# A change to a kernel

A Trainium2 kernel in raw Bass. Each change is traced through the code before it is run; then its result is given, and at the end why.

## The inputs

From the reference program:

~~~python
kernel_name = 'mk_decoder_preln_d1_seqx_r8_a13c59'
~~~

The reference program's inputs, by name, type and shape:

~~~text
x: float32 [4, 256, 256]
itok_BxS_13_99985: int32 [4, 256]
ctx_2048: float32 [4, 256, 256]
L0_attn_wq_codes: float32 [256, 2048]
L0_attn_wq_scales: float32 [8, 2048]
L0_attn_bq: float32 [2048]
L0_attn_wk_codes: float32 [256, 2048]
L0_attn_wk_scales: float32 [8, 2048]
L0_attn_bk: float32 [2048]
L0_attn_wv_codes: float32 [256, 2048]
L0_attn_wv_scales: float32 [8, 2048]
L0_attn_bv: float32 [2048]
L0_attn_wo_codes: float32 [2048, 256]
L0_attn_wo_scales: float32 [64, 256]
L0_attn_bo: float32 [256]
L0_ffn_router_w: float32 [32, 256]
L0_ffn_bias: float32 [32]
L0_ffn_w_gate: float32 [32, 256, 128]
L0_ffn_w_up: float32 [32, 256, 128]
L0_ffn_w_down: float32 [32, 128, 256]
L0_ffn_sw_gate: float32 [256, 128]
L0_ffn_sw_up: float32 [256, 128]
L0_ffn_sw_down: float32 [128, 256]
~~~

## The kernel

This version passes the check below. Parts that the changes do not touch are left out, as marked.

~~~python
from contextlib import ExitStack
import concourse.bass as bass
from concourse import mybir
F32 = mybir.dt.float32
F32R = mybir.dt.float32r
F16 = mybir.dt.float16
BF16 = mybir.dt.bfloat16
U32 = mybir.dt.uint32
I32 = mybir.dt.int32
ALU = mybir.AluOpType
ACT = mybir.ActivationFunctionType
AX = mybir.AxisListType
P = 128
T = 1024
D = 256
NT = T // P
KT = D // P
B, S = 4, 256
H, HD = 16, 128
FEAT = H * HD
QB = 32
G = H // 2
PAIRS = 2 * B
SCALE = float(HD) ** -0.5
EPS = 1e-5
NROUTE = 4
VOCAB = 12500
HALF = 512
NH = T // HALF
HT = NT // NH
SEGS = T // NH // P + NROUTE - 1
WAIT_ROWS, WAIT_COPY = 6, 10
WAIT_LAST, WAIT_RANKS = 6, 7
PARTS = 4
NSEG = NH * SEGS
NE, TOPK, FI = 32, 4, 128
SLOTS = 128
TILES = (T * TOPK + NE * (SLOTS - 1)) // SLOTS + 1
STEPS = 8
USED, LAST = TILES - 1, STEPS - 1
TRIPS = TILES // STEPS
PACK = 4
AHEAD_FROM = 3 * STEPS
RING_AT = {6: 2, 10: 3, 14: 4, 18: 5}
AHEAD_AT = {j: n for n, j in enumerate((7, 8, 9, 11, 12, 13, 15, 16, 17, 19))}
ROWS = T * TOPK // SLOTS
ROW_TRIPS = ROWS // STEPS
LAST_AT, NEED_AT = 20, 22
HOT = NT // 2
assert TRIPS * STEPS == TILES == 64 and STEPS == 2 * PACK
CH = TOPK * NT
EW = 3 * D
Q, K, V, W = 0, 1, 2, 3
H0, VC, H1, WC = 0, 1, 2, 3
def wait(eng, sem, value):
    if isinstance(value, int) and value <= 0:
        return
    eng.wait_ge(sem, value)
def apart(eng):
    eng.nop(nofuse=True)
LAST_SUMS = [(0, 0), (0, 1), (1, 0), (1, 1), (0, 2), (0, 3), (1, 2), (1, 3)]
LAST_ORDER = [(0, 0), (0, 1), (1, 0), (1, 1), (0, 2), (0, 3), (1, 2), (1, 3)]
def slot_tiles(first, last):
    if last:
        return [[("qk", Q, 1, 0), ("w", W, 0, 0)],
                [("qk", K, 1, 0), ("w", W, 0, 1)],
                [("qk", Q, 1, 1), ("v", V, 0, 0)],
                [("v", V, 0, 1), None],
                [("qk", K, 1, 1), ("v", V, 0, 2)],
                [("v", V, 0, 3), None],
                [None, ("w", W, 1, 0)],
                [("w", W, 1, 1), ("w", W, 0, 2), ("w", W, 0, 3), ("w", W, 1, 2), ("w", W, 1, 3)]]
    s = [[("qk", Q, 1, 0), ("w", W, 0, 0)],
         [("qk", K, 1, 0), ("w", W, 0, 1)],
         [("qk", Q, 1, 1), ("v", V, 0, 0)],
         [("v", V, 0, 1), ("w", W, 0, 2)],
         [("v", V, 0, 2), ("qk", K, 1, 1)],
         [("v", V, 0, 3), ("w", W, 0, 3)],
         [("next", Q, 0, 0), ("next", K, 0, 0)],
         [("next", Q, 0, 1), ("next", K, 0, 1)]]
    def tile(t):
        if first and t[0] == "w":
            return ("ctx", None, 0, t[3])
        return t
    return [[tile(t) for t in slot] for slot in s]
PREP_SLOTS = {1: H0, 5: VC, 6: H1, 7: WC}
FIRST_PREP_SLOTS = {3: H0, 5: VC, 6: H1, 7: WC}
WARM, WARM_AGAIN = 20, 7
TURN, ATTEND = 2, 3
DRAIN = ATTEND
PRO_TILES = [("next", Q, 0, 0), ("next", K, 0, 0), ("next", Q, 0, 1), ("next", K, 0, 1)]
class Plan:
    def __init__(self, g):
        self.g = g
        self.first = isinstance(g, int) and g == 0
        self.last = isinstance(g, int) and g == G - 1
        self.slots = slot_tiles(self.first, self.last)
        n = 0
        self.tiles = []
        start = 4 + 16 * g
        for i, slot in enumerate(self.slots):
            for place, t in enumerate(slot):
                if t is not None:
# ... lines 104 to 157 left out
def decoder_layer(nc, a, out):
    ctx = ExitStack()
    with ctx:
        def sb(name, shape, dt=F32):
            return ctx.enter_context(nc.sbuf_tensor(name, shape, dt))
        def sem(name):
            return ctx.enter_context(nc.semaphore(name))
# ... lines 165 to 188 left out
        dest = sb("dest", [P, NT], I32)
# ... lines 190 to 195 left out
        before = sb("before", [P, P], BF16)
# ... lines 197 to 288 left out
        row_of = later("row_of", [TILES, 2])
        xT_all = nc.alloc_sbuf_tensor_at("xT_all", [P, KT, (ROWS + 1) * SLOTS], F32, offset=rows_at)
        rows_end = rows_at + KT * (ROWS + 1) * SLOTS * 4
        assert cursor[0] <= rows_end
        cursor[0] = rows_end
        score_at = cursor[0]
        score = later("score", [P, NT, NE])
        hot = later("hot", [P, 2, NE, TOPK, HOT], F16)
        work = later("work", [P, NE, TOPK, HOT])
        slot_f = later("slot_f", [P, CH])
        extra_e = later("extra_e", [P, NE])
        extra = later("extra", [P, CH])
        y_f = later("y_f", [P, 2, TOPK, HOT])
        gain = later("gain", [P, NT, TOPK])
        ordered, factor = tab[:, :, 0:TOPK], tab[:, :, TOPK:]
        unsorted = later("unsorted", [P, NT, 8])
        y_slot = later("y_slot", [P, NT, TOPK], I32)
        y_kt = later("y_kt", [P, TOPK, NT])
        last_of = later("last_of", [TOPK * NT, 1])
        need_f = later("need_f", [1, TOPK])
        need = later("need", [1, TOPK], I32)
        same = later("same", [P, NT, TOPK, TOPK])
        gsum = later("gsum", [P, NT])
        source = later("source", [P, ROWS], I32)
        column_of = later("column_of", [1, TILES], I32)
        offset_of = later("offset_of", [1, TILES], I32)
        xT = later("xT", [P, 4, KT, SLOTS])
        ysb = later("ysb", [P, STEPS, D])
        xg = x_in
        shared = prob[:, :, :, :].rearrange("p a q k -> p (a q k)").rearrange("p (t d) -> p t d", t=NT)
        gact = x_in[:, 0:2, :]
        gm = prob[:, 0:2, :, :].rearrange("p a q k -> p a (q k)")[:, :, 0:D]
        gu_hi = pT_hi[:, 0, :, :]
        gu_lo = pT_hi[:, 1, :, :]
        ON_VECTOR, ON_TENSOR = (0, 1, 2, 4, 6), (3, 5, 7)
        EARLY, LATE = ON_VECTOR[:3], ON_VECTOR[3:]
        combine_order = [(t, k) for k in range(TOPK - 1) for t in EARLY] + [(t, 0) for t in LATE]
        combine_order += [(t, TOPK - 1) for t in EARLY] + [(t, k) for k in range(1, TOPK) for t in LATE]
        combined = {t: combine_order.index((t, TOPK - 1)) + 1 for t in ON_VECTOR}
        tensor_order = [(3, 0), (3, 1), (3, 2), (5, 0), (5, 1), (5, 2), (3, 3), (7, 0), (7, 1), (7, 2), (5, 3), (7, 3)]
        out_order = (0, 1, 3, 2, 5, 4, 7, 6)
        diag_order = [(t, k) for t in ON_TENSOR for k in range(TOPK)]
        PER = len(ON_TENSOR) * TOPK // 2
        assert PER * P * 4 <= NT * NE * 4 + 2 * (NE * TOPK * HOT * 4)
        diags = [sb("diag0", [P, PER, P]), nc.alloc_sbuf_tensor_at("diag1", [P, PER, P], F32, offset=score_at)]
        zeros = sb("zeros", [1, P], BF16)
        tok_id = sb("tok_id", [P, CH], F16)
        d_x = [sem(f"d_x{half}") for half in range(2)]
        d_b, d_bo, d_tok, d_cw = sem("d_b"), sem("d_bo"), sem("d_tok"), sem("d_cw")
        d_w = [sem(f"d_w{c}") for c in range(4)]
        d_out = sem("d_out")
        p_const = sem("p_const")
        p_kind = sem("p_kind")
        p_own, p_bounds, p_dest, p_seg, p_root = sem("p_own"), sem("p_bounds"), sem("p_dest"), sem("p_seg"), sem("p_root")
        t_rank, v_rank, v_sorted = sem("t_rank"), sem("v_rank"), sem("v_sorted")
        d_xs = [sem(f"d_xs{half}") for half in range(NH)]
        d_xa = [sem(f"d_xa{t}") for t in range(NT)]
        d_x2, d_xt = sem("d_x2"), sem("d_xt")
        a_copy, t_turn, t_tab = sem("a_copy"), sem("t_turn"), sem("t_tab")
        p_rows = sem("p_rows")
        p_many = sem("p_many")
        p_wm, p_q = sem("p_wm"), sem("p_q")
        a_wh = sem("a_wh")
        p_wl = sem("p_wl")
        v_ln = sem("v_ln")
        a_sd = sem("a_sd")
        t_ln, a_ln, v_lnlo = sem("t_ln"), sem("a_ln"), sem("v_lnlo")
        t_b, v_b = sem("t_b"), sem("v_b")
        t_sc = sem("t_sc")
        v_max = sem("v_max")
        a_exp = sem("a_exp")
        v_ri, v_p = sem("v_ri"), sem("v_p")
        t_pT, a_pT, v_pT = sem("t_pT"), sem("a_pT"), sem("v_pT")
        t_o, a_o, v_o = sem("t_o"), sem("a_o"), sem("v_o")
        t_j = sem("t_j")
        a_qk, v_qk = sem("a_qk"), sem("v_qk")
        a_v, v_v = sem("a_v"), sem("v_v")
        v_w = sem("v_w")
        a_c, v_c = sem("a_c"), sem("v_c")
        t_z, a_z = sem("t_z"), sem("a_z")
        v_t = sem("v_t")
        a_g, v_g = sem("a_g"), sem("v_g")
        t_y, v_y = sem("t_y"), sem("v_y")
        d_r, d_sw, d_h = sem("d_r"), sem("d_sw"), sem("d_h")
        d_m = sem("d_m")
        t_rw, v_rw = sem("t_rw"), sem("v_rw")
        a_hf, v_hf = sem("a_hf"), sem("v_hf")
        t_r, a_r, v_r = sem("t_r"), sem("a_r"), sem("v_r")
        t_gu, a_s, v_h = sem("t_gu"), sem("a_s"), sem("v_h")
        t_hT, a_hT, t_dn = sem("t_hT"), sem("a_hT"), sem("t_dn")
        v_sh, y_out = sem("v_sh"), sem("y_out")
        t_x, v_x = sem("t_x"), sem("v_x")
        d_g = [sem(f"d_g{u}") for u in range(STEPS)]
        d_y = [sem(f"d_y{u}") for u in range(STEPS)]
        d_spare = sem("d_spare")
        d_yg = [[sem(f"d_yg{t}_{i}") for i in range(TOPK - 1)] for t in range(NT)]
        v_own = sem("v_own")
        v_cmb = sem("v_cmb")
        v_diag, t_cmb, a_cmb = sem("v_diag"), sem("t_cmb"), sem("a_cmb")
        a_sh, a_row, v_slot, y_done = sem("a_sh"), sem("a_row"), sem("v_slot"), sem("y_done")
        S_SORTED, S_TAB, S_LAST, S_MOST, S_NEED = 1, 2, 3, 4, 5
        bX, bG, bH, bY = bank[0:2], bank[2:4], bank[4:6], bank[6:8]
        SH = NT
        DEEP = ROWS
        def gate_bank(j):
            return bG[j % 2] if j < DEEP else bank[(j + 2) % 4]
        def ring(j):
            return j % 2 if j < DEEP else j % 4
        def used_by(j):
            return SH + (j - 2 if j < DEEP + 2 else j - 4) + 1
        def shared_bank(n):
            return bank[2 + n % 3][:, 0:2 * FI]
        xs_dram = nc.dram_tensor("xs_dram", (T, D), F32, kind="Internal").ap()
        x2_dram = nc.dram_tensor("x2_dram", (T, D + 2 * TOPK), F32, kind="Internal").ap()
        h_dram = nc.dram_tensor("h_dram", (T, D), F32, kind="Internal").ap()
        y_dram = nc.dram_tensor("y_dram", (TILES * SLOTS, D), F32, kind="Internal").ap()
        x_rows = a["x"].rearrange("b s d -> (b s) d").rearrange("(t p) d -> p t d", p=P)
        out_rows = out.rearrange("b s d -> (b s) d").rearrange("(t p) d -> p t d", p=P)
        codes = [a[f"w{n}_codes"].rearrange("(p t) n -> p t n", p=P) for n in "qkv"]
        scales = [a[f"w{n}_scales"] for n in "qkv"]
        wo_codes = a["wo_codes"].rearrange("(h p) n -> p h n", p=P)
        def load_chunk(eng, c, g, parts=(Q, K), what=("codes", "scales")):
            def spread(rows):
                times = P // rows.shape[0]
                return rows.unsqueeze(1).to_broadcast([rows.shape[0], times, rows.shape[1]])
            if c in (H0, H1):
                col = g * (2 * HD) + (0 if c == H0 else HD)
                for m in parts:
                    j = (Q, K).index(m)
                    if "codes" in what:
                        eng.dma_start(st_c[c][:, KT * j:KT * j + KT, :], codes[m][:, :, bass.ds(col, HD)]).then_inc(d_w[c], 16)
                    if "scales" in what:
                        eng.dma_start(st_s[c][:, j, :], spread(scales[m][:, bass.ds(col, HD)])).then_inc(d_w[c], 16)
            elif c == VC:
                col = g * (2 * HD)
                dst_c = st_c[c][:, :, :].rearrange("p (t n) e -> p t (n e)", t=KT)
                dst_s = st_s[c][:, 0:2, :].rearrange("p n e -> p (n e)")
                eng.dma_start(dst_c, codes[V][:, :, bass.ds(col, 2 * HD)]).then_inc(d_w[c], 16)
                eng.dma_start(dst_s, spread(scales[V][:, bass.ds(col, 2 * HD)])).then_inc(d_w[c], 16)
            else:
                dst_c = st_c[c][:, :, :].rearrange("p (h n) e -> p h (n e)", h=2)
                dst_s = st_s[c][:, :, :].rearrange("p (h n) e -> p h (n e)", h=2)
                eng.dma_start(dst_c, wo_codes[:, bass.ds(g * 2, 2), :]).then_inc(d_w[c], 16)
                for hp in range(2):
                    eng.dma_start(dst_s[:, hp, :],
                                  spread(a["wo_scales"][bass.ds(g * 8 + hp * 4, 4), :])).then_inc(d_w[c], 16)
        DMAS = {H0: 4, VC: 2, H1: 4, WC: 3}
        LN_KINDS = [(n, half) for n in range(3) for half in range(NH)]
        POWER = [(1, 1), (2, 1)]
        BY_POOL = (2, 0)
        def ln_steps(n, half):
            return 2 * HT + 1 + (0 if (n, half) == BY_POOL else (4 if (n, half) in POWER else 5) + HT)
        def ln_done(n, half):
            return sum(ln_steps(*kind) for kind in LN_KINDS[:LN_KINDS.index((n, half)) + 1])
        def ln_start(n, half):
            return ln_done(n, half) - ln_steps(n, half)
        def ln_ready(eng, n, half, count):
            if (n, half) == BY_POOL:
                eng.wait_ge(p_rows, count)
            else:
                eng.wait_ge(v_ln, ln_done(n, half) - HT + count)
        def ln_root(pool, n, half):
            pool.wait_ge(v_ln, ln_start(n, half) + 2 * HT + 1)
            hs = slice(half * HT, (half + 1) * HT)
            pool.tensor_tensor(rstd[:, hs], var[:, hs], minus_half[:, hs], ALU.pow).then_inc(p_root, 1)
        R_MEMBER, R_PLACED = 1, 3
        R_SOURCE, R_TILE, R_TABLE = R_PLACED + PARTS, R_PLACED + PARTS + 1, R_PLACED + PARTS + 2
# ... lines 456 to 462 stand in the diff
        TURN_AT = bank[4:6]
        def y_at(n):
            return ENDS[half_of(n)][n % SEGS % 2][:, 0:D]
        def half_of(n):
            return n // SEGS
        def word(n):
            return n + n // SEGS
        PIECES = 16
        block = ctx.enter_context(nc.Block())
        @block.sync
        def _(sp):
            def load_x(eng, half):
                ts = slice(half * HT, (half + 1) * HT)
                eng.dma_start(x_in[:, ts, :], x_rows[:, ts, :]).then_inc(d_x[half], 16)
            load_x(sp, 0)
            load_chunk(sp, H0, 0, (Q, K), ("codes",))
            sp.wait_ge(d_x[0], 16)
            load_x(sp, 1)
            load_chunk(sp, H1, 0)
            load_chunk(sp, VC, 0)
            sp.dma_start(cw[:, :, :, :], a["ctx"].rearrange("e (t p) d -> p e t d", p=P)).then_inc(d_cw, 16)
            for c, n in ((H0, 1), (H1, 2), (VC, 3)):
                sp.wait_ge(p_wl, n)
                load_chunk(sp, c, 1)
            load_chunk(sp, WC, 0)
            sp.dma_start(bo_b[:, :], a["bo"].unsqueeze(0).to_broadcast([P, D])).then_inc(d_bo, 16)
            sp.dma_start(tok[:, :], a["tok"].rearrange("b s -> (b s)").rearrange("(t p) -> p t", p=P),
                         allow_slow_non_contiguous=True).then_inc(d_tok, 16)
            sp.dma_start(rw_rows[:, :], a["router_w"]).then_inc(d_r, 16)
            sp.dma_start(rb[:, :], a["bias"].unsqueeze(0).to_broadcast([P, NE])).then_inc(d_r, 16)
            sp.dma_start(sgu[:, :, 0, :], a["sw_gate"].rearrange("(t p) i -> p t i", p=P)).then_inc(d_sw, 16)
            sp.dma_start(sgu[:, :, 1, :], a["sw_up"].rearrange("(t p) i -> p t i", p=P)).then_inc(d_sw, 16)
            sp.dma_start(sdn[:, :], a["sw_down"]).then_inc(d_sw, 16)
            def reload(g, chunks):
                for c in chunks:
                    sp.wait_ge(p_wl, g * 4 + 3 + {H0: 1, VC: 2, H1: 3, WC: 4}[c])
                    load_chunk(sp, c, g + (1 if c == WC else 2))
            reload(0, (H0, VC, H1, WC))
            with sp.Fori(1, G - 2) as g:
                reload(g, (H0, VC, H1, WC))
            reload(G - 2, (WC,))
            spare = y_dram.rearrange("(n r) d -> n r d", r=T)
            for n in range(TILES * SLOTS // T):
                sp.dma_start(spare[n], a["x"].rearrange("b s d -> (b s) d")).then_inc(d_spare, 16)
            for half in range(NH):
                sp.wait_ge(d_xs[half], 16 * HT)
                for t in range(half * HT, (half + 1) * HT):
                    sp.dma_start(x_acc[:, t, :], xs_dram.rearrange("(t p) d -> t p d", p=P)[t]).then_inc(d_xa[t], 16)
            sp.wait_ge(v_w, 4 * G + 1)
            sp.wait_ge(p_seg, 1)
            EB = NE // 4
            for q in range(4):
                es = slice(q * EB, (q + 1) * EB)
                gate = a["w_gate"][es, :, :].rearrange("e (t p) i -> p e t i", p=P)
# ... lines 517 to 534 left out
            def store(it, last=False):
                first = isinstance(it, int) and it == 0
                for u in range(LAST if last else STEPS):
                    if isinstance(it, int) and it == 1 and u == 6:
                        sp.wait_ge(v_slot, S_TAB)
                        sp.wait_ge(v_sh, NT)
                        sp.dma_start(x2_dram.rearrange("(t p) d -> p t d", p=P), x_all[:, :, :]).then_inc(d_x2, 16)
                    sp.wait_ge(y_out, it * STEPS + u + 1)
                    sp.dma_start(y_dram[bass.ds((it * STEPS + u) * SLOTS, SLOTS), :], ysb[:, u, :]).then_inc(d_y[u], 16)
# ... lines 544 to 564 left out
        def _(pool):
# ... lines 566 to 635 left out
            def places():
# ... lines 637 to 649 left out
                for half in range(NH):
                    hs = slice(half * HT, (half + 1) * HT)
                    ins = pool.tensor_scalar(dest[:, hs], spot_1[:, hs], float(half * HALF), None, ALU.add)
# ... lines 653 to 671 left out
                own(pool.tensor_tensor(past_high[:, :, :], slot_of[:, :, 0:SEGS], sorted_b[:, :, 1:], ALU.add))
                pool.tensor_scalar(past_low[:, :, :], past_low[:, :, :], 0.0, None, ALU.is_ge)
                own(pool.tensor_scalar(past_high[:, :, :], past_high[:, :, :], 0.0, None, ALU.is_lt))
                pool.tensor_tensor(seg_mask[:, :, :], past_low[:, :, :], past_high[:, :, :], ALU.mult).then_inc(p_seg, 1)
            def scatter(half):
                pool.wait_ge(p_dest, 1)
                for t in range(half * HT, (half + 1) * HT):
                    if t % 2 == 0:
                        pool.wait_ge(v_w, Plan(G - 1).w_done_count(t // 2, True))
                    pool.indirect_dma_start(out=xs_dram, out_offset=bass.IndirectOffsetOnAxis(ap=dest[:, t:t + 1], axis=0),
                                            in_=x_acc[:, t, :], in_offset=None).then_inc(d_xs[half], 16)
            def constants():
                pool.iota(steps_of[:, :], pattern=[[SLOTS, NT]], base=0, channel_multiplier=0,
                          allow_small_or_imprecise_dtypes=True).then_inc(p_const, 1)
                pool.iota(tile_no[:, :], pattern=[[0, 1]], base=0, channel_multiplier=1,
                          allow_small_or_imprecise_dtypes=True).then_inc(p_const, 1)
                pool.iota(tile_at[:, :], pattern=[[0, 1]], base=0, channel_multiplier=SLOTS,
                          allow_small_or_imprecise_dtypes=True).then_inc(p_const, 1)
                pool.memset(ones_f[:, :], 1.0).then_inc(p_const, 1)
                pool.iota(tok_id[:, :].rearrange("p (h k t) -> p h k t", h=2, k=TOPK), pattern=[[P * HOT, 2], [0, TOPK], [P, HOT]],
                          base=-T, channel_multiplier=1, allow_small_or_imprecise_dtypes=True).then_inc(p_const, 1)
                pool.memset(ones[:, :], 1.0).then_inc(p_const, 1)
                pool.wait_ge(p_const, 9)
                pool.affine_select(out=before[:, :], in_=ones[:, :], compare_op=ALU.is_gt, fill=0.0,
                                   base=0, pattern=[[1, P]], channel_multiplier=-1).then_inc(p_const, 1)
            def body(pl):
                g = pl.g
                if pl.last:
                    places()
                for c in ((WC,) if pl.last else (H0, VC, H1, WC)):
                    ahead = 0 if c == WC else 1
                    prep(c, pl.weights(c, ahead), (g + ahead) * (16 * DMAS[c]) + 16 * DMAS[c], H0 if pl.last else c)
                    if pl.first and c == H0:
                        add_bias()
                    if pl.first and c == WC:
                        constants()
                        kinds()
                if pl.last:
                    scatter(0)
                    segments()
            for g in range(G):
                body(Plan(g))
            scatter(1)
            ln_root(pool, 1, 1)
            for n in range(PIECES):
                wait(pool, t_z, min(n + 1, NSEG))
                some = SLOTS // PIECES
                pool.iota(iota_s[:, n * some:(n + 1) * some, :], pattern=[[1, some], [0, CH]], base=n * some, channel_multiplier=0,
                          allow_small_or_imprecise_dtypes=True).then_inc(p_many, 1)
                if n == SEGS + 1:
                    ln_pool(pool, 2, 0)
            ln_root(pool, 2, 1)
            pool.wait_ge(d_h, 32)
# ... lines 725 to 736 stand in the diff
            apart(pool)
            needed = [pool.value_load(need[0:1, k:k + 1], min_val=1, max_val=TILES) for k in range(TOPK)]
            pool.wait_ge(d_xt, 16 * NT)
            own(pool.tensor_scalar(y_slot[:, :, :], ordered, -1.0, None, ALU.mult))
            for n, (t, k) in enumerate(gather_order):
                if k == 2:
                    pool.wait_ge(t_x, ROWS)
                if k == 3:
# ... lines 745 to 750 stand in the diff
        def ln_vector(dve, n, half, src):
            base = ln_start(n, half)
            tiles = range(half * HT, (half + 1) * HT)
            hs = slice(half * HT, (half + 1) * HT)
            def statistics(some=tiles):
                for t in some:
                    if n == 1:
                        dve.wait_ge(d_xa[t], 16)
                    dve.bn_stats(bn[:, t, :], src[:, t, :]).then_inc(v_ln, 1)
            def variances():
                for i, t in enumerate(tiles):
                    dve.wait_ge(v_ln, base + i + 1)
                    dve.bn_aggr(mv[:, t, :], bn[:, t, :]).then_inc(v_ln, 1)
                dve.wait_ge(v_ln, base + 2 * HT)
                dve.tensor_scalar(var[:, hs], mv[:, hs, 1], EPS, None, ALU.add).then_inc(v_ln, 1)
            def reciprocals():
                k = base + 2 * HT + 1
                if (n, half) in POWER:
                    dve.wait_ge(p_root, POWER.index((n, half)) + 1)
                else:
                    dve.wait_ge(a_sd, 2 * n + half + 1)
                    k += 1
                    dve.reciprocal(rstd[:, hs], sd[:, hs]).then_inc(v_ln, 1)
                    dve.wait_ge(v_ln, k)
                dve.tensor_tensor(nt1[:, hs], rstd[:, hs], rstd[:, hs], ALU.mult).then_inc(v_ln, 1)
                dve.wait_ge(v_ln, k + 1)
                dve.tensor_tensor(nt1[:, hs], nt1[:, hs], var[:, hs], ALU.mult).then_inc(v_ln, 1)
                dve.wait_ge(v_ln, k + 2)
                dve.tensor_scalar(nt1[:, hs], nt1[:, hs], -0.5, 1.5, ALU.mult, ALU.add).then_inc(v_ln, 1)
                dve.wait_ge(v_ln, k + 3)
                dve.tensor_tensor(rstd[:, hs], rstd[:, hs], nt1[:, hs], ALU.mult).then_inc(v_ln, 1)
                dve.wait_ge(v_ln, k + 4)
            def rows(some=tiles):
                for t in some:
                    o, i = h_row[:, t, :], src[:, t, :]
                    if n == 0:
                        o, i = o.rearrange("p (k c) -> p k c", k=KT), i.rearrange("p (c k) -> p k c", k=KT)
                    dve.tensor_scalar(o, i, mv[:, t, 0:1], rstd[:, t:t + 1],
                                      ALU.subtract, ALU.mult).then_inc(v_ln, 1)
            return statistics, variances, reciprocals, rows
        def ln_scalar(act, n, half):
            act.wait_ge(v_ln, ln_start(n, half) + 2 * HT + 1)
            hs = slice(half * HT, (half + 1) * HT)
            act.activation(sd[:, hs], var[:, hs], ACT.Sqrt).then_inc(a_sd, 1)
        def fetch_table(act, function, at=0):
            act.activation(table[:, at:at + 1], zeros[:, 0:1], function)
        def ln_tensor(pe, n, half, banks):
            for kt in range(KT):
                for i in range(HT):
                    t = half * HT + i
                    ln_ready(pe, n, half, i + 1)
                    mm = pe.transpose(banks[kt][:, i * P:i * P + P], h_row[:, t, kt * P:kt * P + P], ident[:, :])
                mm.then_inc(t_ln, 1)
# ... lines 804 to 823 left out
        def _(pe):
# ... lines 825 to 975 left out
            def kind_part(c, n, kt):
                e = pe.snap(at[word(n) % STEPS], min_val=0, max_val=(NROUTE - 1) * KT * D)
                return c[:, :, :, :].rearrange("p e k d -> p (e k d)")[:, bass.ds(e + kt * D, D)]
# ... lines 979 to 1027 left out
            def gate_up(o, e, xT_of):
                for kt in range(KT):
                    w = sgu[:, kt, :, :].rearrange("p a i -> p (a i)") if e is None else \
                        moe_w[:, :, :].rearrange("p e m -> p (e m)")[:, bass.ds(e + kt * 2 * FI, 2 * FI)]
# ... lines 1032 to 1035 left out
            def down(n, e):
                w = moe_w[:, :, :].rearrange("p e m -> p (e m)")[:, bass.ds(e + 2 * D, D)]
# ... lines 1038 to 1135 left out
            def row_turn(j, u, it):
                wait(pe, d_g[u], it * 16 + 16)
# ... lines 1138 to 1164 left out
                            pe.wait_ge(v_slot, S_SORTED)
                            pe.transpose(bX[0][0:TOPK * NT, D:D + P], y_kt[:, :, :].rearrange("p k t -> p (k t)"),
                                         ident[:, :]).then_inc(t_tab, 1)
                        if j == NEED_AT:
                            pe.transpose(bX[0][0:1, D:D + TOPK * NT], last_of[:, :], ident[0:TOPK * NT, 0:TOPK * NT]).then_inc(t_tab, 1)
                        wait(pe, v_h, j - 1 + SH)
                        gate_up(bG[u % 2][:, 0:2 * FI], expert(j), lambda kt: xT[:, u % 2, kt, :])
                    if j == 0:
                        shared_down(SH - 1)
                    if not (first and u < 1) and u < steps + 1:
                        wait(pe, v_h, j + SH)
                        wait(pe, a_hT, j - 2 + SH)
                        hidden_turn(u - 1 + STEPS, (u - 1) % 2)
                    if not (first and u < 2):
                        wait(pe, a_hT, j - 1 + SH)
                        if first and u == 2:
                            pe.wait_ge(a_sh, SH)
                        wait(pe, y_out, 0 if first and u < 4 else j - 3)
                        down(j - 2, expert(j - 2))
            pe.wait_ge(v_r, R_TABLE)
            load_experts(0, 0)
            load_experts(1, PACK)
            shared_turn(SH - 3)
            row_turn(0, 0, 0)
            shared_down(SH - 3)
            shared_turn(SH - 2)
            pe.wait_ge(d_m, 16 * 20)
            for it in range(ROW_TRIPS - 1):
                trip(it, STEPS, False)
            trip(ROW_TRIPS - 1, STEPS - 1, False)
            for j in range(DEEP, USED + 4):
                if j < USED:
                    wait(pe, v_x, j + 1)
                    wait(pe, v_h, used_by(j))
                    if j == DEEP + 2:
                        wait(pe, a_row, ROWS)
                    gate_up(gate_bank(j)[:, 0:2 * FI], expert(j), lambda kt: xT[:, ring(j), kt, :])
                if DEEP < j < USED + 2:
                    wait(pe, v_h, SH + j - 2 + 1)
                    wait(pe, a_hT, SH + j - 4 + 1)
                    hidden_turn(j - 2, ring(j - 2))
                if j == DEEP:
                    wait(pe, a_hT, SH + j - 2 + 1)
                    wait(pe, y_out, j - 3)
                    down(j - 2, expert(j - 2))
                if j > DEEP + 2:
                    wait(pe, a_hT, SH + j - 4 + 1)
                    wait(pe, y_out, j - 5)
                    down(j - 4, expert(j - 4))
            pe.wait_ge(v_diag, len(diag_order))
            for t, k in tensor_order:
                n = diag_order.index((t, k))
                if k != 1:
                    pe.wait_ge(d_yg[t][place_of(k)], 32 if k == 0 else 16)
                into = bank[ON_TENSOR.index(t)][:, 0:D]
                pe.matmul(into, diags[n // PER][:, n % PER, :], home(k)[:, t, :], start=k == 0, stop=False, skip_group_check=True)
                if k == TOPK - 1:
                    pe.wait_ge(d_xt, 16 * NT)
                    pe.matmul(into, ident[:, :], x_acc[:, t, :], start=False, stop=True, skip_group_check=True).then_inc(t_cmb, 1)
        @block.scalar
        def _(act):
            load_chunk(act, H0, 0, (Q, K), ("scales",))
            def weights_high(c, count, into):
                wait(act, p_wm, count)
                act.copy(w_hi[into][:, :, :], st_c[c][:, :, :]).then_inc(a_wh, 1)
            ln_scalar(act, 0, 0)
            weights_high(H0, 1, H0)
            ln_high(act, 0, 0, FIRST[0])
            ln_scalar(act, 0, 1)
            act.wait_ge(p_const, 2)
            fetch_table(act, ACT.Exp)
            act.wait_ge(v_b, 1)
            def proj_high(pl, t, number, pos):
                kind, m, hp, n = t
                src = bJ[pos % 2]
                if kind == "w":
                    return
                wait(act, t_j, number + 1)
                if kind == "ctx":
                    act.copy(cT_hi[:, n, :, :].rearrange("p a b -> p (a b)"), src[:, :]).then_inc(a_c, 1)
                    return
                if kind == "v":
                    if n == 0:
                        wait(act, t_o, pl.pair(0))
                    act.copy(v_hi[:, 2 * n:2 * n + 2, :, :].rearrange("p t h d -> p (t h d)"), src[:, :]).then_inc(a_v, 1)
                    return
                g_h = 0 if pl is None else (pl.g + (1 if kind == "next" else 0)) * 2 + hp
                if n == 0 and pl is not None:
                    wait(act, t_sc, pl.pair(B) if kind == "next" else pl.pair(0))
                apart(act)
                act.activation(qk_hi[:, hp, m, n * HALF:(n + 1) * HALF], src[:, :], ACT.Identity,
                               bias=b_col[:, bass.ds(g_h + m * H, 1)]).then_inc(a_qk, 1)
            def exponentials(pl, i):
                p = pl.pair(i)
                wait(act, v_max, p + 1)
                wait(act, t_pT, p - 3 if not (pl.first and i < 4) else 0)
                for qt in range(2):
                    ex = act.activation(prob[:, i % 4, qt, :], bS[i % 2][:, qt * S:(qt + 1) * S], ACT.Exp,
                                        bias=nmax[:, i % 2, qt:qt + 1], scale=-1.0,
                                        accum_out=rsum[:, i % 2, qt:qt + 1])
                ex.then_inc(a_exp, 1)
            for pos, t in enumerate(PRO_TILES):
                if pos == 2:
                    ln_high(act, 0, 1, FIRST[1])
                    weights_high(H1, 2, H1)
                    exponentials(Plan(0), 0)
                proj_high(None, t, pos, pos)
            weights_high(VC, 3, VC)
            def prob_high(pl, j):
                wait(act, t_pT, pl.pair(j) + 1)
                wait(act, t_o, pl.pair(j) - 1 if not (pl.first and j < 2) else 0)
                act.copy(pT_hi[:, j % 2, :, :].rearrange("p a b -> p (a b)"), bP[j % 2][:, :]).then_inc(a_pT, 1)
            def heads_high(pl, j):
                hp, b = pl.pair_of(j)
# ... lines 1279 to 1283 left out
                act.activation(oT_hi[:, hp, b * S:(b + 1) * S], bO[j % 2][:, 0:S], ACT.Identity,
                               bias=b_col[:, bass.ds(head, 1)]).then_inc(a_o, 1)
# ... lines 1286 to 1325 left out
            def segment_copy(n):
# ... lines 1327 to 1331 left out
                act.copy(h_seg[:, n % 2, :], hT_tiles[:, :, :, :, :].rearrange("p t l k s -> p (t l k s)")[:, bass.ds(at, 2 * KT * P)]).then_inc(a_copy, 1)
# ... lines 1333 to 1447 left out
        def _(dve):
# ... lines 1449 to 1462 left out
            def proj_low(pl, t, number, pos, final=False):
# ... lines 1464 to 1480 left out
                else:
                    wait(dve, a_qk, pos + 1 if pl is None else pl.qk_count(t))
                    g_h = 0 if pl is None else (pl.g + (1 if kind == "next" else 0)) * 2 + hp
                    dve.scalar_tensor_tensor(out=qk_lo[:, hp, m, n * HALF:(n + 1) * HALF], in0=src[:, :],
                                             scalar=b_col[:, bass.ds(g_h + m * H, 1)],
# ... lines 1486 to 1509 left out
            def heads_low(pl, j):
# ... lines 1511 to 1513 left out
                dve.scalar_tensor_tensor(out=oT_lo[:, hp, b * S:(b + 1) * S], in0=bO[j % 2][:, 0:S],
                                         scalar=b_col[:, bass.ds(head, 1)], in1=oT_hi[:, hp, b * S:(b + 1) * S],
# ... lines 1516 to 1570 left out
            def routed_sum(n):
# ... lines 1572 to 1574 left out
                here = x_all[:, :, :].rearrange("p t d -> p (t d)")[:, bass.ds(row, D)]
# ... lines 1576 to 1740 left out
            def tile_copy(j, u, rows):
                wait(dve, a_row, rows)
                wait(dve, t_gu, used_by(j))
                dve.tensor_copy(xT[:, ring(j), :, :],
                                xT_all[:, :, bass.ds(row_of_tile(j), SLOTS)]).then_inc(v_x, 1)
# ... lines 1746 to 1780 left out
                                            y_f[:, half, :, :].rearrange("p k t -> p t k"), -1.0, None, ALU.mult)
                own(ins)
            def order(first):
                for t in range(first, first + HT):
                    ins = dve.max(tab[:, t, :], unsorted[:, t, :])
                own(ins)
            def last_slots():
                dve.wait_ge(t_tab, 1)
                dve.tensor_reduce(last_of[:, :], bX[0][0:TOPK * NT, D:D + P], AX.X, ALU.max).then_inc(v_slot, 1)
            def tiles_needed():
                dve.wait_ge(t_tab, 2)
                dve.tensor_reduce(need_f[:, :], bX[0][0:1, D:D + TOPK * NT].rearrange("p (k t) -> p k t", k=TOPK),
                                  AX.X, ALU.max).then_inc(v_slot, 1)
                dve.wait_ge(v_slot, S_MOST)
                own(dve.tensor_copy(need[:, :], need_f[:, :]))
                own(dve.tensor_scalar(need[:, :], need[:, :], 7, None, ALU.logical_shift_right))
                dve.tensor_scalar(need[:, :], need[:, :], 1, None, ALU.add).then_inc(v_slot, 1)
            def add_shared(t):
                dve.wait_ge(a_sh, t + 1)
                dve.tensor_tensor(x_acc[:, t, :], shared[:, t, :], x_acc[:, t, :], ALU.add).then_inc(v_sh, 1)
            def trip(it, rows, last, beside, behind={}):
                steps = LAST if last else STEPS
                for u in range(steps):
                    j = it * STEPS + u
                    if j in RING_AT:
                        load_rows(RING_AT[j], RING_AT[j] % 2 * PACK)
                    if j in AHEAD_AT:
                        load_ahead(AHEAD_AT[j])
                    if u < steps - 1 or not last:
                        tile_copy(j + 1, u + 1, j + 2 if u < rows else ROWS)
                    for work_beside in beside.get(u, ()):
                        work_beside()
                    product(j, j + SH)
                    for work_behind in behind.get(u, ()):
                        work_behind()
            def diagonals(first, n):
                for i in range(first, first + n):
                    t, k = diag_order[i]
                    dve.tensor_scalar(diags[i // PER][:, i % PER, :], ident[:, :], factor[:, t, k:k + 1], None, ALU.mult).then_inc(v_diag, 1)
            extra_of()
            load_rows(0, 0)
            load_rows(1, PACK)
            dve.wait_ge(t_gu, SH)
            tile_copy(0, 0, 1)
            pairs = [(half, slice(k, k + 2)) for half in range(2) for k in (0, 2)]
            trip(0, STEPS, False, {u: (lambda u=u: (extra_sum if u % 2 else extra_work)(*pairs[u // 2]),) for u in range(STEPS)},
                 {u: (lambda u=u: add_shared(u - 2),) for u in range(2, STEPS)})
            trip(1, STEPS, False, {0: (lambda: gain_work(0),), 1: (lambda: gain_sum(0),), 2: (lambda: gain_work(1),),
                                   3: (lambda: gain_sum(1),), 4: (gain_scale,), 5: (slots,), 6: (lambda: order(0),), 7: (gain_placed,)},
                 {4: (lambda: add_shared(6),), 5: (lambda: add_shared(7),), 6: (lambda: order(HT),), 7: (gain_order,)})
            trip(2, STEPS, False, {LAST_AT % STEPS: (last_slots,), NEED_AT % STEPS: (tiles_needed,)})
            trip(ROW_TRIPS - 1, STEPS - 1, False, {})
            tile_copy(DEEP + 1, 0, ROWS)
            tile_copy(DEEP + 2, 0, ROWS)
            dve.wait_ge(y_out, DEEP - 1)
            for j in range(DEEP, USED):
                if j == USED - len(diag_order):
                    dve.wait_ge(d_xt, 16 * NT)
                if j + 3 < USED:
                    tile_copy(j + 3, 0, ROWS)
                if USED - len(diag_order) <= j:
                    diagonals(j - USED + len(diag_order), 1)
                product(j, j + SH)
                if j > DEEP + 2:
                    n = j - 4
                    wait(dve, t_dn, SH + n + 1)
                    wait(dve, d_y[n % STEPS], (n // STEPS + 1) * 16)
                    dve.tensor_copy(ysb[:, n % STEPS, :], bY[n % 2][:, 0:D]).then_inc(y_out, 1)
            dve.wait_ge(v_sh, NT)
            for n, (t, k) in enumerate(combine_order):
                if k != 1:
                    dve.wait_ge(d_yg[t][place_of(k)], 32 if k == 0 else 16)
                wait(dve, v_cmb, combine_order.index((t, k - 1)) + 1 if k else 0)
                dve.scalar_tensor_tensor(out=x_acc[:, t, :], in0=home(k)[:, t, :], scalar=factor[:, t, k:k + 1],
                                         in1=x_acc[:, t, :], op0=ALU.mult, op1=ALU.add).then_inc(v_cmb, 1)
_INS = {"x": "x", "tok": "itok_BxS_13_99985", "ctx": "ctx_2048",
        **{n: f"L0_attn_{n}" for n in ("wq_codes", "wq_scales", "bq", "wk_codes", "wk_scales", "bk",
                                       "wv_codes", "wv_scales", "bv", "wo_codes", "wo_scales", "bo")},
        **{n: f"L0_ffn_{n}" for n in ("router_w", "bias", "w_gate", "w_up", "w_down",
                                      "sw_gate", "sw_up", "sw_down")}}
def kernel(**inputs):
    import numpy as _np
    import concourse.bacc as _bacc
    from concourse import mybir as _mybir
    from concourse.bass_utils import run_bass_kernel_spmd as _run
    nc = _bacc.Bacc("TRN2", target_bir_lowering=False, num_devices=1)
    arrays, args = {}, {}
    for short, name in _INS.items():
        arr = _np.ascontiguousarray(inputs[name])
        arrays[f"in_{short}"] = arr
        args[short] = nc.dram_tensor(f"in_{short}", arr.shape, _mybir.dt.from_np(arr.dtype), kind="ExternalInput").ap()
    out = nc.dram_tensor("out_0", (B, S, D), _mybir.dt.float32, kind="ExternalOutput").ap()
    decoder_layer(nc, args, out)
    r = _run(nc, [arrays], core_ids=[0])
    return r.results[0]["out_0"]
~~~

## The check

Each version is built for the chip and then run in the instruction-level simulator with its race detector on. The run must end, and the outputs must be finite and agree with the reference within bounds. A version can fail by a data race, a semaphore race, a deadlock, NaN or inf, wrong values, a read of memory that it has not written, or a refusal by the build. The simulator fills memory that was never written with NaN and refuses most reads of bytes that still belong to an earlier tile. The race detector takes semaphore waits and drains, with what follows from them, as order. Queue order serves between TensorE's matmuls and transposes, except in the row-tile case below; on another engine it does not order a compute instruction's write after an earlier compute instruction's read, whatever the distance. It also counts as data races, when nothing orders them, two engines on one PSUM bank and 32-partition quadrant, reads included; two matmuls from different row tiles of one tiling mode into one bank and quadrant; and two Pool instructions in which different Q7 cores both read or both write the same 16 partitions, the cores being counted from each operand's start partition. A wait on an engine's compute instruction covers its earlier compute instructions. Most reads of SBUF or PSUM bytes last written under another tensor's name are refused, padding included.

## Change 1, to the kernel above

~~~diff
--- before.py
+++ after.py
@@ -456,7 +456,7 @@
         gather_order = [(t, k) for k in range(TOPK) for t in (range(NT) if k < TOPK - 1 else out_order)]
         def place_of(k):
             return max(0, k - 1)
-        FIRST_BESIDE = 32
+        FIRST_BESIDE, FLIGHT = 32, 2
         def home(k):
             return yg[1][:, 1] if k == 0 else yg[0][:, 1] if k == 1 else yg[0][:, 0] if k == 2 else yg[1][:, 0]
         Z_AT = bank[2:4]
@@ -725,12 +725,15 @@
             pool.wait_ge(v_r, R_SOURCE)
             for n in range(ROWS):
                 wait(pool, t_x, n - min(STEPS, 4 + n // 6) + 1)
+                if n >= FLIGHT:
+                    pool.wait_ge(d_g[(n - FLIGHT) % STEPS], ((n - FLIGHT) // STEPS + 1) * 16)
                 pool.indirect_dma_start(out=xg[:, n % STEPS, :], out_offset=None, in_=h_dram,
                                         in_offset=bass.IndirectOffsetOnAxis(ap=source[:, n:n + 1], axis=0),
                                         bounds_check=T - 1, oob_is_err=False).then_inc(d_g[n % STEPS], 16)
             pool.wait_ge(d_x2, 16)
             for t in range(NT):
                 pool.wait_ge(t_gu, SH + ROWS - STEPS - 2 + t)
+                wait(pool, d_xt, (t - FLIGHT + 1) * 16)
                 pool.indirect_dma_start(out=x_all[:, t, :], out_offset=None, in_=x2_dram,
                                         in_offset=bass.IndirectOffsetOnAxis(ap=dest[:, t:t + 1], axis=0)).then_inc(d_xt, 16)
             pool.wait_ge(v_slot, S_NEED)
@@ -745,6 +748,9 @@
                     pool.wait_ge(v_sh, NT)
                 pool.wait_ge(t_gu, SH + min(USED, FIRST_BESIDE + n * 15 // 16))
                 pool.wait_ge(y_done, needed[k])
+                if n >= FLIGHT:
+                    t_old, k_old = gather_order[n - FLIGHT]
+                    pool.wait_ge(d_yg[t_old][place_of(k_old)], 32 if k_old == 1 else 16)
                 apart(pool)
                 pool.indirect_dma_start(out=home(k)[:, t, :], out_offset=None, in_=y_dram,
                                         in_offset=bass.IndirectOffsetOnAxis(ap=y_slot[:, t, k:k + 1], axis=0)).then_inc(d_yg[t][place_of(k)], 16)
~~~

### Trace

1. The hunks, in order.
- Hunk 1 adds the Python constant `FLIGHT = 2`. It touches no memory.
- Hunk 2a adds a Pool wait on `d_g[(n-2) % 8]` before each row gather from n = 2. The gathers write `xg` slots.
- Hunk 2b adds a Pool wait on the single semaphore `d_xt`, value `(t-1)*16`, before the gathers into `x_all[:, t, :]`.
- Hunk 3 adds a Pool wait on `d_yg[t_old][place_of(k_old)]`, value 32 or 16, before each of the 32 final gathers.
- No buffer, bank or shape changes.

2. Hunk 1: `FIRST_BESIDE` keeps 32, and it is read in `min(USED, FIRST_BESIDE + n * 15 // 16)`. The printed code uses `FLIGHT` only in the added lines. Closed.

3. Hunk 2a: ROWS = 1024*4/128 = 32 and STEPS = 8.
- n = 2 waits `d_g[0]` ≥ 16, the full count of gather 0.
- n = 10 waits `d_g[0]` ≥ 32, reached by gathers 0 and 8.
- n = 31 waits `d_g[5]` ≥ 64, reached by gathers 5, 13, 21 and 29.

Can increments of two gathers mix under one of these values? Gather 8 is the second to raise `d_g[0]`. Pool issues it after n = 2 has waited for `d_g[0]` ≥ 16, so gather 0 is already complete. In general gather m+8 comes after the wait made at m+2. At each wait, every increment issued so far on that semaphore is needed to reach the value. The slot index closes this.

4. Can hunk 2a hang? The awaited gather was issued two trips earlier on the same engine, and once issued its DMA waits on nothing. The older `wait(pool, t_x, n - min(STEPS, 4 + n // 6) + 1)` comes first and is unchanged. At n = 8 it asks for 4 turns, which need gathers 0 to 3, all issued. No cycle arises.

5. Hunk 2b, by hand with NT = 8, through `wait(pool, d_xt, (t - FLIGHT + 1) * 16)`:
- t = 0 gives -16 and t = 1 gives 0. The helper returns for `value <= 0`, so no instruction is emitted for either.
- t = 2 gives 16, t = 3 gives 32, and t = 7 gives 96.

All eight gathers carry `.then_inc(d_xt, 16)`.

6. Which increments can meet the wait at t = 2? Gathers 0 and 1 have both been issued. Between them stands only `pool.wait_ge(t_gu, SH + ROWS - STEPS - 2 + t)`, which follows PE progress and not gather 0's completion. Up to 32 can therefore arrive on `d_xt`, and the wait asks for 16. The Trainium skill (DMA: Bandwidth & Descriptors) says that a DMA's increment is gathered from SDMA engines that finish independently. It says that with two DMAs in flight on one semaphore, early completions of the later can fill the count of the earlier, so each in-flight slot needs its own semaphore. Eight from each gather, or sixteen from gather 1, would satisfy 16.

7. Does anything else order gather 0 before gather 1? Both come from the Pool queue. The same page states that DMAs through the same queue are not ordered in completion. `d_xt` is raised only here in the printed code, and the consumers wait for `16 * NT`, the whole total, which is unambiguous. The added value is a partial total. At t = 3 the need is 32 with gathers 0, 1 and 2 issued, up to 48, and so on to t = 7 with 96 out of 112. Six waits are ambiguous.

8. Does the ambiguous wait also expose data? Each gather writes a different `x_all[:, t, :]`, and the readers await 128. The early pass lets no stale byte through, so the fault is in the semaphore order alone and not in values.

9. Hunk 3: `place_of(0) = place_of(1) = 0`, so `d_yg[t][0]` is shared by k = 0 and k = 1.
- n = 2 waits `d_yg[0][0]` ≥ 16 for (0, 0). The gather (0, 1) is at n = 8, later on Pool, so only gather (0, 0) can meet 16.
- n = 10 waits for (0, 1) with 32. Both have been issued and both are needed.
- n = 18 looks back to (0, 2), value 16 on index 1, its only increment.
- n = 31 looks back to n = 29. The order `out_order` puts tile 5 at its fifth place from n = 24 to 31 and tile 4 at its sixth, so the wait is on `d_yg[4][2]` ≥ 16, raised once.

Each is unambiguous.

10. Could hunk 3 stall? The awaited DMA is always two gathers back and already issued. The `apart(pool)` nop still stands directly before the gather. Closed.

11. Ranking: hunks 2a and 3 hold because each reuse of their semaphores is separated by a wait. Hunk 2b has a single counter with two gathers outstanding and a partial target. It is first met at t = 2, and the ambiguity follows from issue order on every schedule. The forecast is a semaphore race on `d_xt`, with no wrong value needed to show it.

Verdict before the run: it fails with a semaphore race (chance of passing: 7 in 100).

### Result

The version failed with a semaphore race.

~~~text
SemaphoreRace: Pool (I-1102) waits for semaphore $132 d_xt >= 16, which can be met by Pool (I-1094) (incremented it to 16) and also by Pool (I-1098) (incremented it to 32): on hardware the wait may pass after either.
~~~

## Trying a fix

Step 6 found it: Pool's wait for d_xt >= 16 at t = 2 can be met by I-1094 or I-1098, gathers 0 and 1. A repair must make each awaited total cover every gather issued. Waiting once per pair does so and leaves d_xt's readers unchanged.

~~~diff
--- before.py
+++ after.py
@@ -734,5 +734,6 @@
             for t in range(NT):
                 pool.wait_ge(t_gu, SH + ROWS - STEPS - 2 + t)
-                wait(pool, d_xt, (t - FLIGHT + 1) * 16)
+                if t % FLIGHT == 0:
+                    wait(pool, d_xt, t * 16)
                 pool.indirect_dma_start(out=x_all[:, t, :], out_offset=None, in_=x2_dram,
                                         in_offset=bass.IndirectOffsetOnAxis(ap=dest[:, t:t + 1], axis=0)).then_inc(d_xt, 16)
~~~

The waits become 32, 64 and 96 at t = 2, 4 and 6, each the sum of all increments issued so far, and later gathers follow the wait. At most two gathers stay outstanding. The final total of 128 is unchanged, and each awaited DMA is already issued, so no hang arises. The remaining risk is a fault in the d_yg waits, hidden so far because the run stopped earlier; steps 9 and 10 speak against it. Chance of passing: 92 in 100.

The patched version passed the check.

The run confirms that the paired waits end the semaphore race and that the `d_g` and `d_yg` waits beside them pass; the patched version was not run on a chip. The patch cures the fault with more order than a limit of two needs: gather 2 now waits for gather 1 as well as gather 0, so overlap across pairs is given up. The "must" of the try is too strong: by the rule below, two semaphores used in turn, each awaited at its own full count, would also do, with the waits of the readers of `d_xt` changed to match.

## Why change 1 failed

The deciding rule, behind the message and the skill's page on DMA: a wait for part of a shared semaphore's total races with an increment that it does not count when the wait can also be met by that increment in place of one that it counts, and that increment is ordered neither after the wait nor after the increments that it counts. Before the change, the printed waits on `d_xt` asked for the full `16 * NT`.

On a chip the early pass is real, but it only loosens the limit: the gathers write distinct tiles, and the printed consumers still wait for 128.

The trace in hindsight. The forecast was right, by the true cause: step 6 decided it, and step 7 closed the question of queue order. Recounted, its six waits and the 96 against 112 at t = 7 hold.

Step 1 is false in "before each of the 32 final gathers": `if n >= FLIGHT` leaves out n = 0 and 1, so 30 gathers get the wait.

The patched version leaves the `d_g` and `d_yg` waits of hunks 2a and 3 as they were, and the check accepts them, as steps 3, 4, 9 and 10 argued. Step 8 (no stale byte) fits the printed waits; the runs neither confirm nor deny it.

To carry over. When a limit on DMAs in flight is added by waiting for a partial total, check whether a DMA that the total does not count raises the same semaphore without being ordered after the wait or after the increments that it counts. Either one semaphore per slot in flight, each reused only after its own full count, or a wait on the issuing engine for the total of everything issued so far makes the wait unambiguous.
